# A change to a kernel

A Trainium2 kernel in raw Bass. Each change is traced through the code before it is run; then its result is given, and at the end why.

## The inputs

From the reference program:

~~~python
kernel_name = 'mk_prb_d1_jaxref_r8_2b400a'
_drawn_inputs = setup_inputs
def setup_inputs(seed: int=0):
    np.random.seed(seed)
    _w = jnp.asarray
    def _L0_attn_setup():
        import jax, jax.numpy as jnp
        import numpy as np
        B, S, D, H, F = (4, 1024, 128, 16, 64)
        DK = D // H
        EPS = 1e-06
        def _heads(x, W, b):
            y = jnp.einsum('bsd,de->bse', x, W) + b
            return y.reshape(x.shape[0], x.shape[1], H, DK).transpose(0, 2, 1, 3)
        key = jax.random.key(seed)
        ks = jax.random.split(key, 6)
        scale = 1.0 / np.sqrt(D)
        x = jax.random.normal(ks[0], (B, S, D), dtype=jnp.float32)
        Wq = jax.random.normal(ks[1], (D, D), dtype=jnp.float32) * scale
        Wk = jax.random.normal(ks[2], (D, D), dtype=jnp.float32) * scale
        Wv = jax.random.normal(ks[3], (D, D), dtype=jnp.float32) * scale
        Wo = jax.random.normal(ks[4], (D, D), dtype=jnp.float32) * scale
        rw = jax.random.normal(ks[5], (H, DK, F), dtype=jnp.float32) / np.sqrt(DK)
        zb = jnp.zeros((D,), dtype=jnp.float32)
        return {'x': x, 'Wq': Wq, 'bq': zb, 'Wk': Wk, 'bk': zb, 'Wv': Wv, 'bv': zb, 'Wo': Wo, 'bo': zb, 'rw': rw}
    _L0_attn_in = _L0_attn_setup()
    def _L0_ffn_setup():
        import jax, jax.numpy as jnp
        import numpy as np
        E, H, I = (8, 128, 512)
        B, S = (4, 256)
        key = jax.random.key(seed)
        k0, k1, k2, k3 = jax.random.split(key, 4)
        s = 0.02
        return {'hidden_states': jax.random.normal(k0, (B, S, H), dtype=jnp.float32), 'w1': jax.random.normal(k1, (E, H, I), dtype=jnp.float32) * s, 'b1': jnp.zeros((E, I), dtype=jnp.float32), 'w2': jax.random.normal(k2, (E, I, H), dtype=jnp.float32) * s, 'b2': jnp.zeros((E, H), dtype=jnp.float32), 'wr': jax.random.normal(k3, (H, E), dtype=jnp.float32) * s, 'br': jnp.zeros((E,), dtype=jnp.float32)}
    _L0_ffn_in = _L0_ffn_setup()
    _d = {'L0_attn_x': _L0_attn_in['x'], 'L0_attn_Wq': _L0_attn_in['Wq'], 'L0_attn_bq': _L0_attn_in['bq'], 'L0_attn_Wk': _L0_attn_in['Wk'], 'L0_attn_bk': _L0_attn_in['bk'], 'L0_attn_Wv': _L0_attn_in['Wv'], 'L0_attn_bv': _L0_attn_in['bv'], 'L0_attn_Wo': _L0_attn_in['Wo'], 'L0_attn_bo': _L0_attn_in['bo'], 'L0_attn_rw': _L0_attn_in['rw'], 'L0_ffn_w1': _L0_ffn_in['w1'], 'L0_ffn_b1': _L0_ffn_in['b1'], 'L0_ffn_w2': _L0_ffn_in['w2'], 'L0_ffn_b2': _L0_ffn_in['b2'], 'L0_ffn_wr': _L0_ffn_in['wr'], 'L0_ffn_br': _L0_ffn_in['br']}
    _x0 = _d['L0_attn_x']
    _d['L0_attn_x'] = jax.random.normal(jax.random.fold_in(jax.random.key(seed), 1), (16, 256, 128), dtype=_x0.dtype)
    del _x0
    return _d
def setup_inputs(seed=0):
    import zlib
    import numpy as np
    out = dict(_drawn_inputs(seed))
    spreads = {'L0_attn_bq': (0.0, 0.8),
     'L0_attn_bk': (0.0, 0.8),
     'L0_attn_bv': (0.0, 0.1),
     'L0_attn_bo': (0.0, 0.1),
     'L0_ffn_b1': (0.0, 0.636),
     'L0_ffn_b2': (0.0, 0.1),
     'L0_ffn_br': (0.0, 0.1)}
    factors = {}
    for name, (base, spread) in spreads.items():
        noise = np.random.default_rng([zlib.crc32(name.encode()), seed]).standard_normal(out[name].shape)
        drawn = base * np.exp(spread * noise) if base else spread * noise
        out[name] = jnp.asarray(drawn.astype(out[name].dtype))
    for name, factor in factors.items():
        out[name] = (out[name] * factor).astype(out[name].dtype)
    return out
~~~

## The kernel

This version passes the check below. Parts that the changes do not touch are left out, as marked.

~~~python
from contextlib import ExitStack
import concourse.bass as bass
from concourse import mybir
F32 = mybir.dt.float32
F32R = mybir.dt.float32r
BF16 = mybir.dt.bfloat16
I32 = mybir.dt.int32
ALU = mybir.AluOpType
ACT = mybir.ActivationFunctionType
AX = mybir.AxisListType
P = 128
D = 128
NBATCH, S = 16, 256
K = S // P
TILES = NBATCH * K
ROWS = NBATCH * S
H, DK, F = 16, 8, 64
G = 4
GH = H // G
GD = GH * DK
NC = H * F // P
HD = D // NC
E, I = 8, 512
IB = I // P
SLOTS = TILES + E - 1
XW = D + 2
CB = 2
CT = CB * K
CN = CB * S
# ... lines 30 to 45 stand in the diff
    ctx = ExitStack()
    with ctx:
        def sb(name, shape, dt):
            return ctx.enter_context(nc.sbuf_tensor(name, shape, dt))
        def sem(name):
# ... lines 51 to 58 stand in the diff
        ones_f = sb("ones_f", [P, XW], F32)
        wq_sb = sb("wq_sb", [P, D], F32)
        wk_sb = sb("wk_sb", [P, D], F32)
        wvr_sb = sb("wvr_sb", [P, VW], F32)
        wo_sb = sb("wo_sb", [P, D], F32)
        bq_col = sb("bq_col", [P, 1], F32)
# ... lines 65 to 71 left out
        ln_eps = sb("ln_eps", [P, 1], F32)
        comp = sb("comp", [P, CW], F32)
# ... lines 74 to 87 stand in the diff
        v_all = sb("v_all", [P, TILES, VW], F32)
        logits = v_all[:, :, D:VW]
        v_ones = [sb(f"v_ones{n}", [P, K, NC, 2 * HD], F32) for n in range(2)]
# ... lines 91 to 98 left out
        o_bias = [sb(f"o_bias{n}", [P, 2], F32) for n in range(2)]
        ka = [sb(f"ka{n}", [P, 2 * S], F32) for n in range(2)]
# ... lines 101 to 107 stand in the diff
        rank_i = sb("rank_i", [P, RT, E], I32)
        rank_w = sb("rank_w", [P, RT, E], F32)
# ... lines 110 to 119 left out
        place_a = sb("place_a", [P, E, TILES], F32)
# ... lines 121 to 126 stand in the diff
        expert_f = sb("expert_f", [P, SLOTS], F32)
        expert_no = sb("expert_no", [P, SLOTS], I32)
# ... lines 129 to 142 stand in the diff
        o_ps_t = ctx.enter_context(nc.psum_tensor("o_bank", [P, 512], F32))
        w_ps_t = ctx.enter_context(nc.psum_tensor("w_bank", [P, 512], F32))
# ... lines 145 to 147 left out
        v_bank = [t[:, 0:K * VW].rearrange("p (k n) -> p k n", k=K) for t in (o_ps_t, w_ps_t)]
        rank_bank = w_ps_t[:, 0:E * TILES].rearrange("p (e t) -> p e t", e=E)
# ... lines 150 to 158 stand in the diff
        eps_ready = sem("eps_ready")
        consts_ready = sem("consts_ready")
        rank_ready = sem("rank_ready")
        mask_ready = sem("mask_ready")
        bits_ready = sem("bits_ready")
# ... lines 164 to 172 stand in the diff
        qk_ps, qk_saved = sem("qk_ps"), sem("qk_saved")
# ... lines 174 to 195 stand in the diff
                eng.wait_ge(s, n)
        block = ctx.enter_context(nc.Block())
        @block.sync
        def _(sp):
# ... lines 200 to 206 left out
            sp.dma_start(wvr_sb[:, 0:D], Wv).then_inc(wts_in, 16)
            sp.dma_start(wvr_sb[:, D:VW], wr).then_inc(wts_in, 16)
            sp.dma_start(bq_col[:, :], bq.rearrange("(p a) -> p a", a=1)).then_inc(wts_in, 16)
            sp.dma_start(bk_col[:, :], bk.rearrange("(p a) -> p a", a=1)).then_inc(wts_in, 16)
            load_x(2)
            sp.wait_ge(vr_parts, 1)
# ... lines 213 to 256 stand in the diff
            def then(ins):
                steps[0] += 1
                ins.then_inc(pool_step, 1)
                pool.wait_ge(pool_step, steps[0])
# ... lines 261 to 265 left out
            def split_rows(c):
                then(pool.tensor_copy(comp_part[0][:, c], comp[:, c]))
                then(pool.tensor_tensor(comp[:, c], comp[:, c], comp_part[0][:, c], ALU.subtract))
                then(pool.tensor_copy(comp_part[1][:, c], comp[:, c]))
                then(pool.tensor_tensor(comp[:, c], comp[:, c], comp_part[1][:, c], ALU.subtract))
                return pool.tensor_copy(comp_part[2][:, c], comp[:, c])
            def normalise(c):
                pool.wait_ge(rstd_ready, c + 1)
                for t in range(c * CT, c * CT + NORM[c]):
                    ins = pool.tensor_scalar(rows_all[:, t, 0:D], x_all[:, t // K, (t % K) * D:(t % K + 1) * D],
# ... lines 276 to 289 stand in the diff
            pool.iota(row_i[:, :], [[0, 1]], base=0, channel_multiplier=1).then_inc(mask_ready, 1)
            then(pool.memset(before[:, :], 1.0))
            pool.affine_select(out=before[:, :], in_=before[:, :], compare_op=ALU.is_gt, fill=0.0, base=0,
                               pattern=[[1, P]], channel_multiplier=-1).then_inc(mask_ready, 1)
            then(pool.memset(keep[:, :, :], 1.0))
            pool.memset(keep[:, :, 0:1], 0.0).then_inc(mask_ready, 1)
            for n in range(2):
                pool.memset(k_feat[n][:, :, P:P + 1], EPS).then_inc(mask_ready, 1)
            for n in range(2):
# ... lines 299 to 315 stand in the diff
                pool.tensor_scalar(o_bias[b % 2][:, :], kv_sum[b % 2][:, :], EPS, den_eps[:, 0:1], ALU.mult, ALU.add) \
                    .then_inc(bias_ready, 1)
            def spread_v(b):
                pool.wait_ge(v_saved, b + 1)
# ... lines 320 to 328 stand in the diff
            for b in range(NBATCH):
# ... lines 330 to 363 stand in the diff
        @block.tensor
        def _(pe):
# ... lines 366 to 456 left out
            def out_project(b):
                pe.wait_ge(ka_ready, b + 3)
                due(pe, r_ready, b)
                for k in range(K):
                    pe.matmul(wo_bank[:, k * D:(k + 1) * D], ones_b[:, :], bias_o, start=True, stop=False)
                    ins = pe.matmul(wo_bank[:, k * D:(k + 1) * D], ka[(b + 3) % 2][:, S + k * P:S + (k + 1) * P], wo_sb[:, :],
                                    start=False, stop=True)
                ins.then_inc(wo_ps, 1)
            pe.wait_ge(rw_in, 16 * H)
            pe.wait_ge(qk_saved, 2 * CHUNKS)
            for i in range(NBATCH):
# ... lines 468 to 479 stand in the diff
                    pe.wait_ge(placed, 2)
# ... lines 481 to 485 left out
                    turn_outputs(i - 2)
# ... lines 487 to 524 stand in the diff
                    pe.wait_ge(y_ready, j - 1)
                pe.matmul(bank, ones_b[:, :], b2_rows[:, bass.ds(e * D, D)], start=True, stop=False)
                for a in range(IB):
                    ins = pe.matmul(bank, hidden_T[u][:, a * P:(a + 1) * P], w2_sb[:, bass.ds(e * IB * D + a * D, D)],
# ... lines 529 to 575 stand in the diff
        def _(act):
# ... lines 577 to 583 stand in the diff
            def deviation(c):
                act.wait_ge(mv_ready, c + 1)
                t = slice(c * CT, (c + 1) * CT)
                act.activation(std[:, t], meanvar[:, t, 1], ACT.Sqrt, bias=ln_eps[:, 0:1]).then_inc(std_ready, 1)
# ... lines 588 to 591 left out
            def save_qk(c, n):
                bank, bias, dst = ((q_bank, bq_col, q_all), (k_bank, bk_col, k_all))[n]
                act.wait_ge(qk_ps, 2 * c + n + 1)
                act.activation(dst[:, c * CN:(c + 1) * CN], bank[c % 2], ACT.Identity, bias=bias[:, 0:1]).then_inc(qk_saved, 1)
            def save_v(c, h):
                act.wait_ge(v_ps, 2 * c + h + 1)
                at = K * (CB * c + h)
                act.activation(v_all[:, at:at + K, :], v_bank[h], ACT.Copy) \
# ... lines 600 to 607 stand in the diff
            save_xnT(0)
# ... lines 609 to 629 left out
            def save_outputs(b):
# ... lines 631 to 634 left out
                for par in range(2):
                    act.activation(pk[s][:, par, :], o_bank[:, par * S:(par + 1) * S], ACT.Identity,
                                   bias=o_bias[s][:, par:par + 1]).then_inc(pk_ready, 1)
            def save_turned(i):
                lo = 0 if i <= NBATCH else S
                hi = 2 * S if i >= 3 else S
                act.wait_ge(turn_ps, i)
# ... lines 642 to 648 stand in the diff
                    act.wait_ge(gate_in, 1)
                    act.activation(gate_e[:, :], gate_d[:, :], ACT.Exp).then_inc(gate_exp, 1)
                if i >= 2:
                    save_outputs(i - 2)
# ... lines 653 to 686 stand in the diff
                for t in range(c * CT, (c + 1) * CT):
                    ins = dve.bn_stats(stats[:, t, :], x_all[:, t // K, (t % K) * D:(t % K + 1) * D])
                ins.then_inc(stats_ready, 1)
                dve.wait_ge(stats_ready, c + 1)
                for t in range(c * CT, (c + 1) * CT):
                    ins = dve.bn_aggr(meanvar[:, t, :], stats[:, t, :])
# ... lines 693 to 698 left out
            def then(ins):
                steps[0] += 1
                ins.then_inc(route, 1)
                dve.wait_ge(route, steps[0])
# ... lines 703 to 716 left out
            def normalise(c):
                dve.wait_ge(rstd_ready, c + 1)
                for t in range(c * CT + NORM[c], (c + 1) * CT):
                    ins = dve.tensor_scalar(rows_all[:, t, 0:D], x_all[:, t // K, (t % K) * D:(t % K + 1) * D],
                                            meanvar[:, t, 0:1], rstd[:, t:t + 1], ALU.subtract, ALU.mult)
                ins.then_inc(xn_dve, 1)
            for c in range(3):
# ... lines 724 to 730 stand in the diff
                    row_stats(c + 3)
# ... lines 732 to 739 left out
            dve.tensor_tensor(gate_d[:, :], top8[:, :, 1], top8[:, :, 0], ALU.subtract).then_inc(gate_in, 1)
            dve.wait_ge(mask_ready, 1)
            then(dve.tensor_scalar(bit_i[:, 0:1], row_i[:, :], 3, 1, ALU.arith_shift_right, ALU.bitwise_and))
            then(dve.tensor_scalar(bit_i[:, 1:2], row_i[:, :], 4, 1, ALU.arith_shift_right, ALU.bitwise_and))
            then(dve.tensor_copy(bit_f[:, :], bit_i[:, :]))
            then(dve.tensor_copy(head_mask[:, F:P], strided(bit_f[:, 0:1], [(0, F)])))
# ... lines 746 to 752 stand in the diff
                then(dve.tensor_tensor_scan(tiles_upto[:, :], ones_f[:, 0:E], tiles_f[:, :], 0.0, ALU.mult, ALU.add))
                then(dve.tensor_tensor(first_slot[:, :], tiles_upto[:, :], tiles_f[:, :], ALU.subtract))
                then(dve.tensor_scalar(first_slot[:, :], first_slot[:, :], float(P), None, ALU.mult))
            def place_rows():
                then(dve.tensor_tensor(place_a[:, :, :], rank_bank, strided(first_slot[:, 0:1], [(1, E), (0, TILES)]),
# ... lines 758 to 764 stand in the diff
            def name_experts():
                then(dve.tensor_tensor(passed[:, :, :], strided(slot_no[:, 0:1], [(1, SLOTS), (0, E)]),
                                       strided(tiles_upto[:, 0:1], [(0, SLOTS), (1, E)]), ALU.is_ge))
                then(dve.tensor_reduce(expert_f[:, :], passed[:, :, :], AX.X, ALU.add))
                dve.tensor_scalar(expert_no[:, :], expert_f[:, :], float(E - 1), None, ALU.min).then_inc(placed, 1)
# ... lines 770 to 775 left out
            def q_relu(b):
                s = b % 2
                dve.wait_ge(qf_ps, b + 1)
                due(dve, o_ps, b - 1)
                dve.tensor_scalar(q_feat[s][:, NC // 2:NC, :].rearrange("p c n -> p (c n)"), feat[1][:, :],
# ... lines 781 to 788 stand in the diff
                dve.reciprocal(inv_den[:, :].rearrange("p (c h) -> p c h", h=2),
                               strided(o_bank[:, HD:HD + 1], [(2 * HD, K * NC), (DK, 2)])).then_inc(inv_ready, 1)
# ... lines 791 to 795 left out
            def mask_kv(b):
# ... lines 797 to 800 left out
                for par in range(2):
                    dve.scalar_tensor_tensor(out=kv_T[s][:, par, :], in0=kv_bank[:, par, 0:P],
# ... lines 803 to 809 stand in the diff
                    residual(i - 4)
# ... lines 811 to 816 left out
                if i == 1:
# ... lines 818 to 873 stand in the diff
def kernel(L0_attn_x, L0_attn_Wq, L0_attn_bq, L0_attn_Wk, L0_attn_bk, L0_attn_Wv, L0_attn_bv, L0_attn_Wo, L0_attn_bo,
# ... lines 875 to 890 left out
~~~

## The check

Each version is built for the chip and then run in the instruction-level simulator with its race detector on. The run must end, and the outputs must be finite and agree with the reference within bounds. A version can fail by a data race, a semaphore race, a deadlock, NaN or inf, wrong values, a read of memory that it has not written, or a refusal by the build. The simulator fills memory that was never written with NaN and refuses most reads of bytes that still belong to an earlier tile.

## Change 1, to the kernel above

~~~diff
--- before.py
+++ after.py
@@ -30,16 +30,24 @@
 CHUNKS = NBATCH // CB
 VW = D + E
 RT = 8
+MERGED = 11
+LATE = NBATCH - MERGED
+AHEAD = 8
 SLOT_RING = 10
-RES_RING = 6
 Y_RING = 8
-RING = 3
+W1_RING = 4
+X_RING = 4
+H_RING = 4
+HID = 3
+REGS = 3
 EARLY = 4
+EARLY_X = {1: range(K * MERGED, K * MERGED + 3), 2: range(K * MERGED + 3, K * MERGED + 6), 3: range(K * MERGED + 6, TILES)}
 NORM = [2] + [3] * (CHUNKS - 1)
-COMP = I * E // P
 COMP2 = D * E // P
 BP = (2 * D + E) // E
-CW = COMP + COMP2 + E
+CW = COMP2 + E
+RW = 2 * XW
+WX = I + IB
 LN_EPS = 1e-5
 EPS = 1e-6
 def build(nc, x, Wq, bq, Wk, bk, Wv, bv, Wo, bo, rw, w1, b1, w2, b2, wr, br, out):
@@ -51,8 +59,9 @@
             return ctx.enter_context(nc.semaphore(name))
         def strided(ap, dims):
             return bass.AP(ap.tensor, ap.offset, [list(ap.ap[0])] + [list(d) for d in dims])
-        sorted_x = nc.dram_tensor("sorted_x", [SLOTS * P, XW], F32, kind="Internal").ap()
-        resid = nc.dram_tensor("resid", [ROWS, D], F32, kind="Internal").ap()
+        sorted_r = nc.dram_tensor("sorted_r", [SLOTS * P, RW], F32, kind="Internal").ap()
+        w1x = nc.dram_tensor("w1x", [E * P, WX], F32, kind="Internal").ap()
+        halves = sorted_r.rearrange("q (h w) -> (q h) w", h=2)
         ident = sb("ident", [P, P], F32)
         before = sb("before", [P, P], BF16)
         ones_b = sb("ones_b", [P, P], BF16)
@@ -74,14 +83,12 @@
         comp_part = [sb(f"comp_part{n}", [P, CW], BF16) for n in range(3)]
         bias_vro = sb("bias_vro", [P, VW + D], BF16)
         bias_vr, bias_o = bias_vro[:, 0:VW], bias_vro[:, VW:VW + D]
-        b1_rows = sb("b1_rows", [P, E * I], BF16)
         b2_rows = sb("b2_rows", [P, E * D], BF16)
-        w1_hi = sb("w1_hi", [P, E * I], F32R)
-        w1_lo = sb("w1_lo", [P, E * I], F32R)
-        stage = [sb(f"stage{n}", [P, 2 * I], F32) for n in range(2)]
+        b1_in = sb("b1_in", [E * IB, P], F32)
+        b1_T = sb("b1_T", [P, E * IB], F32)
+        w2_sb = sb("w2_sb", [P, E * IB * D], F32)
         x_all = sb("x_all", [P, NBATCH, K * D], F32)
-        rows_all = sb("rows_all", [P, TILES, XW], F32)
-        w2_sb = rows_all[:, :, :].rearrange("p t w -> p (t w)")[:, 0:E * IB * D]
+        rows_all = sb("rows_all", [P, TILES, RW], F32)
         xnT = [sb(f"xnT{n}", [P, CN], F32) for n in range(2)]
         q_all = sb("q_all", [P, NBATCH * S], F32)
         k_all = sb("k_all", [P, NBATCH * S], F32)
@@ -101,7 +108,6 @@
         pk = [sb(f"pk{n}", [P, 2, S], F32) for n in range(2)]
         inv_den = sb("inv_den", [P, K * H], F32)
         attn_tok = [sb(f"attn_tok{n}", [P, K, D], F32) for n in range(2)]
-        res = [sb(f"res{n}", [P, K * D], F32) for n in range(2)]
         warm = sb("warm", [P, 1], F32)
         top8 = sb("top8", [P, TILES, E], F32)
         is_top = sb("is_top", [P, RT, E], F32)
@@ -121,6 +127,8 @@
         place_b = sb("place_b", [P, E, TILES], F32)
         place_f = sb("place_f", [P, TILES], F32)
         place_i = sb("place_i", [P, TILES], I32)
+        place_x = sb("place_x", [P, TILES], I32)
+        place_r = sb("place_r", [P, TILES], I32)
         slot_no_i = sb("slot_no_i", [P, SLOTS], I32)
         slot_no = sb("slot_no", [P, SLOTS], F32)
         passed = sb("passed", [P, SLOTS, E], F32)
@@ -129,14 +137,11 @@
         gate_d = sb("gate_d", [P, TILES], F32)
         gate_e = sb("gate_e", [P, TILES], F32)
         gate_s = sb("gate_s", [P, TILES], F32)
-        slot_rows = [xnT[u // 3][:, (u % 3) * XW:(u % 3 + 1) * XW] if u < 6 else sb(f"slot_rows{u}", [P, XW], F32)
-                     for u in range(SLOT_RING)]
-        res_slot = [k_all[:, u * D:(u + 1) * D] for u in range(RES_RING)]
-        xsT_hi = [sb(f"xsT_hi{u}", [P, P], F32R) for u in range(RING)]
-        xsT_lo = [sb(f"xsT_lo{u}", [P, P], F32R) for u in range(RING)]
-        hidden = [q_all[:, u * I:(u + 1) * I] for u in range(RING)]
-        hidden_T = [q_all[:, (RING + u) * I:(RING + u + 1) * I] for u in range(RING)]
-        y_sb = [k_all[:, (RES_RING + u) * D:(RES_RING + u + 1) * D] for u in range(Y_RING)]
+        slot_rows = [sb(f"slot_rows{u}", [P, RW], F32) for u in range(SLOT_RING)]
+        w1_slot = [sb(f"w1_slot{u}", [P, WX], F32) for u in range(W1_RING)]
+        xsT = [sb(f"xsT{u}", [P, P], F32) for u in range(X_RING)]
+        hidden_T = [q_all[:, u * I:(u + 1) * I] for u in range(H_RING)]
+        y_sb = [k_all[:, u * D:(u + 1) * D] for u in range(Y_RING)]
         feat = [ctx.enter_context(nc.psum_tensor(f"feat{n}", [P, 1024], F32)) for n in range(2)]
         kv_ps_t = ctx.enter_context(nc.psum_tensor("kv_bank", [P, 512], F32))
         kt_ps_t = ctx.enter_context(nc.psum_tensor("kt_bank", [P, 512], F32))
@@ -150,9 +155,9 @@
         count_bank = w_ps_t[:, E * TILES:E * TILES + E]
         kv_bank = kv_ps_t[:, 0:2 * (P + 1)].rearrange("p (a n) -> p a n", a=2)
         o_bank, kt_bank, wo_bank = o_ps_t[:, :], kt_ps_t[:, :], w_ps_t[:, 0:K * D]
-        hid_bank = [feat[0][:, 0:I], feat[0][:, I:2 * I]]
-        hidT_bank = [feat[1][:, 0:I], feat[1][:, I:2 * I]]
-        xsT_bank = kv_ps_t[:, 0:P]
+        b1_bank = w_ps_t[:, 512 - E * IB:512]
+        hid_bank = [feat[0][:, 0:I], feat[0][:, I:2 * I], feat[1][:, 0:I]]
+        xsT_bank = [kv_ps_t[:, 0:P], feat[1][:, I:I + P]]
         y_bank = [o_ps_t[:, 0:D], kt_ps_t[:, 0:D]]
         zeroed = sem("zeroed")
         ones_made = sem("ones_made")
@@ -164,9 +169,9 @@
         pool_step = sem("pool_step")
         x_in = [sem(f"x_in{c}") for c in range(CHUNKS)]
         wts_in, wo_in, vr_in, b_in, rw_in = sem("wts_in"), sem("wo_in"), sem("vr_in"), sem("b_in"), sem("rw_in")
-        vr_parts, b_parts, vro_in, b12_in = sem("vr_parts"), sem("b_parts"), sem("vro_in"), sem("b12_in")
-        stage_in = [sem(f"stage_in{n}") for n in range(4)]
-        w1_ready, w2_in, filled = sem("w1_ready"), sem("w2_in"), sem("filled")
+        vr_parts, b_parts, vro_in, b2_in = sem("vr_parts"), sem("b_parts"), sem("vro_in"), sem("b2_in")
+        b1_ready, w1x_in = sem("b1_ready"), sem("w1x_in")
+        w2_in, filled = sem("w2_in"), sem("filled")
         stats_ready, mv_ready, std_ready, rstd_ready = sem("stats_ready"), sem("mv_ready"), sem("std_ready"), sem("rstd_ready")
         xn_ready, xn_dve = sem("xn_ready"), sem("xn_dve")
         xnT_ps, xnT_ready = sem("xnT_ps"), sem("xnT_ready")
@@ -174,22 +179,22 @@
         v_ps, v_saved = sem("v_ps"), sem("v_saved")
         v_spread = sem("v_spread")
         route, spread = sem("route"), sem("spread")
-        counted, gate_in, gate_exp, placed, scattered = sem("counted"), sem("gate_in"), sem("gate_exp"), sem("placed"), sem("scattered")
+        counted, gate_in, gate_exp, placed = sem("counted"), sem("gate_in"), sem("gate_exp"), sem("placed")
+        x_moved, r_moved = sem("x_moved"), sem("r_moved")
         kf_ps, qf_ps, kv_ps, turn_ps = sem("kf_ps"), sem("qf_ps"), sem("kv_ps"), sem("turn_ps")
         o_ps, pkT_ps, wo_ps = sem("o_ps"), sem("pkT_ps"), sem("wo_ps")
         k_act, k_dve, q_act, q_dve = sem("k_act"), sem("k_dve"), sem("q_act"), sem("q_dve")
         kv_ready, bias_ready, ka_ready, pk_ready = sem("kv_ready"), sem("bias_ready"), sem("ka_ready"), sem("pk_ready")
         inv_ready, tok_ready = sem("inv_ready"), sem("tok_ready")
-        r_ready, r_stored = sem("r_ready"), [sem(f"r_stored{n}") for n in range(2)]
+        r_ready = sem("r_ready")
         slot_in = [sem(f"slot_in{u}") for u in range(SLOT_RING)]
-        res_in = [sem(f"res_in{u}") for u in range(RES_RING)]
-        xsT_ps, xs_hi, xs_lo = sem("xsT_ps"), sem("xs_hi"), sem("xs_lo")
+        r_in = [sem(f"r_in{u}") for u in range(AHEAD)]
+        w1_in = [sem(f"w1_in{u}") for u in range(W1_RING)]
+        xsT_ps, xsT_ready = sem("xsT_ps"), sem("xsT_ready")
         hid_ps, hid_ready = sem("hid_ps"), sem("hid_ready")
-        hidT_ps, hidT_ready = sem("hidT_ps"), sem("hidT_ready")
         y_ps, y_gated, y_ready = sem("y_ps"), sem("y_gated"), sem("y_ready")
         y_out = [sem(f"y_out{u}") for u in range(Y_RING)]
         x_b = x.rearrange("b (p k) d -> b p (k d)", k=K)
-        res_b = resid.rearrange("(b p k) d -> b p (k d)", p=P, k=K)
         out_rows = out.rearrange("b s d -> (b s) d")
         def due(eng, s, n):
             if n > 0:
@@ -213,44 +218,59 @@
             sp.wait_ge(zeroed, 3)
             for n in range(3):
                 sp.dma_start(bias_vro[n:n + 1, :].rearrange("a (p e) -> a p e", e=E),
-                             comp_part[n][0:BP, COMP + COMP2:CW]).then_inc(vro_in, 16)
+                             comp_part[n][0:BP, COMP2:CW]).then_inc(vro_in, 16)
             for c in range(3, CHUNKS):
                 load_x(c)
             for h in range(H):
                 sp.dma_start(rw_bd[h * DK:(h + 1) * DK, (h % GH) * F:(h % GH + 1) * F], rw[h]).then_inc(rw_in, 16)
-            sp.wait_ge(zeroed, 5)
+            sp.wait_ge(ones_made, 1)
+            sp.dma_start(sorted_r[:, 0:XW].rearrange("(j p) w -> p j w", p=P),
+                         strided(ones_f[:, :], [(0, SLOTS), (1, XW)])).then_inc(filled, 16)
+            sp.dma_start(w1x[:, 0:I], w1.rearrange("e p n -> (e p) n")).then_inc(w1x_in, 16)
+            sp.dma_start(w2_sb[:, :].rearrange("p (e a d) -> p e a d", e=E, a=IB),
+                         w2.rearrange("e (a p) d -> p e a d", p=P)).then_inc(w2_in, 16)
+            sp.wait_ge(zeroed, 4)
             sp.wait_ge(b_parts, 1)
             for n in range(3):
-                sp.dma_start(b1_rows[n:n + 1, :].rearrange("a (p e) -> a p e", e=COMP),
-                             comp_part[n][:, 0:COMP]).then_inc(b12_in, 16)
                 sp.dma_start(b2_rows[n:n + 1, :].rearrange("a (p e) -> a p e", e=COMP2),
-                             comp_part[n][:, COMP:COMP + COMP2]).then_inc(b12_in, 16)
-            sp.wait_ge(ones_made, 1)
-            sp.dma_start(sorted_x.rearrange("(j p) w -> p j w", p=P),
-                         strided(ones_f[:, :], [(0, SLOTS), (1, XW)])).then_inc(filled, 16)
-            for n in range(2):
-                sp.dma_start(stage[n][:, :].rearrange("p (e n) -> p e n", e=2),
-                             w1[2 * n:2 * n + 2].rearrange("e p n -> p e n")).then_inc(stage_in[n], 16)
-            def store_res(b):
-                sp.wait_ge(r_ready, b + 1)
-                sp.dma_start(res_b[b], res[b % 2][:, :]).then_inc(r_stored[b % 2], 16)
+                             comp_part[n][:, 0:COMP2]).then_inc(b2_in, 16)
+            sp.wait_ge(b1_ready, 1)
+            sp.dma_start(w1x[:, I:WX].rearrange("(e p) a -> p e a", p=P),
+                         b1_T[:, :].rearrange("p (e a) -> p e a", a=IB)).then_inc(w1x_in, 16)
+            w1_reg = [sp.alloc_register(f"w1_of{n}") for n in range(2)]
+            def load_w1(j):
+                sp.reg_load(w1_reg[j % 2], expert_no[0:1, j:j + 1])
+                e = sp.snap(w1_reg[j % 2], min_val=0, max_val=E - 1)
+                due(sp, hid_ps, j - W1_RING + 1)
+                due(sp, hid_ready, IB * (j - W1_RING + 1))
+                sp.dma_start(w1_slot[j % W1_RING][:, :], w1x[bass.ds(e * P, P), :]).then_inc(w1_in[j % W1_RING], 16)
+            def load_x_part(j):
+                sp.dma_start(slot_rows[j][:, 0:XW], sorted_r[j * P:(j + 1) * P, 0:XW]).then_inc(slot_in[j], 16)
+            def load_r_part(j):
+                sp.dma_start(slot_rows[j][:, XW:RW], sorted_r[j * P:(j + 1) * P, XW:RW]).then_inc(r_in[j], 16)
             def load_slot(j):
                 u = j % SLOT_RING
                 due(sp, y_out[(j - SLOT_RING) % Y_RING], 16 * ((j - SLOT_RING) // Y_RING + 1))
-                sp.dma_start(slot_rows[u][:, :], sorted_x[j * P:(j + 1) * P, :]).then_inc(slot_in[u], 16)
-            for b in range(NBATCH - 8):
-                store_res(b)
-            sp.wait_ge(scattered, 16 * TILES)
-            for j in range(2):
-                load_slot(j)
-            sp.dma_start(w2_sb.rearrange("p (e a d) -> p e a d", e=E, a=IB),
-                         w2.rearrange("e (a p) d -> p e a d", p=P)).then_inc(w2_in, 16)
-            for j in range(2, SLOT_RING):
-                load_slot(j)
-            for b in range(NBATCH - 8, NBATCH):
-                store_res(b)
-            for j in range(SLOT_RING, SLOTS):
-                load_slot(j)
+                sp.dma_start(slot_rows[u][:, :], sorted_r[j * P:(j + 1) * P, :]).then_inc(slot_in[u], 16)
+            sp.wait_ge(w1x_in, 32)
+            sp.wait_ge(placed, 3)
+            for j in range(W1_RING):
+                load_w1(j)
+            sp.wait_ge(x_moved, 16 * TILES)
+            for j in range(AHEAD):
+                load_x_part(j)
+            sp.wait_ge(r_moved, 16 * LATE * K)
+            for j in range(AHEAD):
+                load_r_part(j)
+                if j < 4:
+                    load_w1(j + W1_RING)
+            for j in range(AHEAD, SLOTS):
+                load_w1(j)
+                if j == AHEAD:
+                    load_slot(j)
+                    load_slot(j + 1)
+                if j + 2 < SLOTS:
+                    load_slot(j + 2)
         @block.gpsimd
         def _(pool):
             steps = [0]
@@ -276,14 +296,14 @@
                                              meanvar[:, t, 0:1], rstd[:, t:t + 1], ALU.subtract, ALU.mult)
                 ins.then_inc(xn_ready, 1)
             pool.wait_ge(vr_in, 16 * 3)
-            split_rows(slice(COMP + COMP2, CW)).then_inc(vr_parts, 1)
+            split_rows(slice(COMP2, CW)).then_inc(vr_parts, 1)
             normalise(0)
             then(pool.iota(rank_i[:, :, :], [[0, RT], [-1, E]], base=E, channel_multiplier=0))
             pool.tensor_copy(rank_w[:, :, :], rank_i[:, :, :]).then_inc(rank_ready, 1)
             for c in range(1, 4):
                 normalise(c)
-            pool.wait_ge(b_in, 16 * 2)
-            split_rows(slice(0, COMP + COMP2)).then_inc(b_parts, 1)
+            pool.wait_ge(b_in, 16)
+            split_rows(slice(0, COMP2)).then_inc(b_parts, 1)
             pool.memset(ones_f[:, :], 1.0).then_inc(ones_made, 1)
             for c in range(4, CHUNKS):
                 normalise(c)
@@ -299,17 +319,9 @@
                 pool.memset(v_ones[n][:, :, :, HD:2 * HD], 1.0).then_inc(mask_ready, 1)
             then(pool.iota(slot_no_i[:, :], [[1, SLOTS]], base=0, channel_multiplier=0))
             pool.tensor_copy(slot_no[:, :], slot_no_i[:, :]).then_inc(mask_ready, 1)
+            pool.memset(rows_all[:, :, XW + D:RW], 0.0).then_inc(mask_ready, 1)
             pool.iota(rows_all[:, :, D + 1:XW].bitcast(I32), [[K * P, NBATCH], [1, K]], base=0, channel_multiplier=K) \
                 .then_inc(mask_ready, 1)
-            def split_w1(n):
-                c = slice(n * 2 * I, (n + 1) * 2 * I)
-                pool.wait_ge(stage_in[n], 16)
-                then(pool.tensor_copy(w1_hi[:, c], stage[n % 2][:, :]))
-                pool.tensor_tensor(w1_lo[:, c], stage[n % 2][:, :], w1_hi[:, c], ALU.subtract).then_inc(w1_ready, 1)
-                if n < 2:
-                    pool.wait_ge(w1_ready, n + 1)
-                    pool.dma_start(stage[n][:, :].rearrange("p (e n) -> p e n", e=2),
-                                   w1[2 * n + 4:2 * n + 6].rearrange("e p n -> p e n")).then_inc(stage_in[n + 2], 16)
             def out_bias(b):
                 pool.wait_ge(kv_ready, 2 * (b + 1))
                 due(pool, pk_ready, 2 * (b - 1))
@@ -320,9 +332,15 @@
                 due(pool, kv_ps, b - 1)
                 pool.tensor_copy(v_ones[b % 2][:, :, :, 0:HD],
                                  v_all[:, K * b:K * (b + 1), 0:D].rearrange("p k (c d) -> p k c d", d=HD)).then_inc(v_spread, 1)
-            def scatter(t):
-                pool.indirect_dma_start(sorted_x, bass.IndirectOffsetOnAxis(ap=place_i[:, t:t + 1], axis=0),
-                                        rows_all[:, t, :], None).then_inc(scattered, 16)
+            def move_x(t):
+                pool.indirect_dma_start(halves, bass.IndirectOffsetOnAxis(ap=place_x[:, t:t + 1], axis=0),
+                                        rows_all[:, t, 0:XW], None).then_inc(x_moved, 16)
+            def move_r(t):
+                pool.indirect_dma_start(halves, bass.IndirectOffsetOnAxis(ap=place_r[:, t:t + 1], axis=0),
+                                        rows_all[:, t, XW:RW], None).then_inc(r_moved, 16)
+            def move_both(t):
+                pool.indirect_dma_start(sorted_r, bass.IndirectOffsetOnAxis(ap=place_i[:, t:t + 1], axis=0),
+                                        rows_all[:, t, :], None).then_inc(x_moved, 16)
             pool.wait_ge(bits_ready, 1)
             for b in range(2):
                 spread_v(b)
@@ -330,34 +348,30 @@
                 out_bias(b)
                 if b + 2 < NBATCH:
                     spread_v(b + 2)
-                if b == 2:
+                if b == 1:
                     pool.wait_ge(placed, 2)
                     pool.wait_ge(filled, 16)
-                    pool.wait_ge(mask_ready, 9)
-                if 2 <= b < 10:
-                    for t in range(4 * (b - 2), 4 * (b - 1)):
-                        scatter(t)
-                if 10 <= b < 14:
-                    split_w1(b - 10)
-            def fetch_res(j):
-                pool.wait_ge(slot_in[j % SLOT_RING], 16 * (j // SLOT_RING + 1))
-                due(pool, y_ready, j - RES_RING + 1)
-                pool.indirect_dma_start(res_slot[j % RES_RING], None, resid,
-                                        bass.IndirectOffsetOnAxis(ap=slot_rows[j % SLOT_RING][:, D + 1:XW].bitcast(I32), axis=0),
-                                        bounds_check=ROWS - 1, oob_is_err=False).then_inc(res_in[j % RES_RING], 16)
+                    pool.wait_ge(mask_ready, 10)
+                if 1 <= b < 4:
+                    for n, t in enumerate(EARLY_X[b]):
+                        if n < 2:
+                            pool.wait_ge((kf_ps, qf_ps)[n], b + 2)
+                        move_x(t)
+                if 4 <= b < 4 + MERGED:
+                    pool.wait_ge(r_ready, b - 3)
+                    for k in range(K):
+                        pool.wait_ge((kf_ps, qf_ps)[k], b + 2)
+                        move_both(K * (b - 4) + k)
+            for b in range(MERGED, NBATCH):
+                pool.wait_ge(r_ready, b + 1)
+                for k in range(K):
+                    move_r(K * b + k)
             def put(j):
                 pool.wait_ge(y_ready, j + 1)
                 pool.indirect_dma_start(out_rows, bass.IndirectOffsetOnAxis(ap=slot_rows[j % SLOT_RING][:, D + 1:XW].bitcast(I32), axis=0),
                                         y_sb[j % Y_RING], None, bounds_check=ROWS - 1, oob_is_err=False) \
                     .then_inc(y_out[j % Y_RING], 16)
-            for n in range(2):
-                pool.wait_ge(r_stored[n], 16 * NBATCH // 2)
-            AHEAD = 4
-            for j in range(AHEAD):
-                fetch_res(j)
             for j in range(SLOTS):
-                if j + AHEAD < SLOTS:
-                    fetch_res(j + AHEAD)
                 put(j)
             for u in range(Y_RING):
                 pool.wait_ge(y_out[u], 16 * ((SLOTS - 1 - u) // Y_RING + 1))
@@ -468,12 +482,14 @@
                 k_features(i)
                 if i == 0:
                     pe.wait_ge(spread, 2)
-                    pe.wait_ge(mask_ready, 9)
+                    pe.wait_ge(mask_ready, 10)
                     pe.wait_ge(v_saved, 2 * CHUNKS)
                     pe.matmul(rank_bank, before[:, :], onehot[:, :, :], start=True, stop=False)
                     pe.matmul(rank_bank, ones_b[:, :], earlier[:, :, :], start=False, stop=True)
                     pe.matmul(count_bank, ones_b[:, :], strided(upto[:, 0, TILES - 1:TILES], [(TILES, E)]),
                               start=True, stop=True).then_inc(counted, 1)
+                    pe.wait_ge(b_in, 32)
+                    pe.transpose(b1_bank, b1_in[:, :], ident[0:E * IB, 0:E * IB]).then_inc(counted, 1)
                 if i >= 2:
                     outputs(i - 2)
                 if i == 4:
@@ -487,38 +503,28 @@
                 if i >= 1:
                     turn(i)
                 key_values(i)
-            expert_reg = [pe.alloc_register(f"expert{n}") for n in range(RING)]
+            expert_reg = [pe.alloc_register(f"expert{n}") for n in range(REGS)]
             def read_expert(j):
-                pe.reg_load(expert_reg[j % RING], expert_no[0:1, j:j + 1])
+                pe.reg_load(expert_reg[j % REGS], expert_no[0:1, j:j + 1])
             def expert_in(j):
-                return pe.snap(expert_reg[j % RING], min_val=0, max_val=E - 1)
+                return pe.snap(expert_reg[j % REGS], min_val=0, max_val=E - 1)
             def turn_slot(j):
                 pe.wait_ge(slot_in[j % SLOT_RING], 16 * (j // SLOT_RING + 1))
-                due(pe, xs_hi, j)
-                due(pe, xs_lo, j)
-                pe.transpose(xsT_bank, slot_rows[j % SLOT_RING][:, 0:D], ident[:, :]).then_inc(xsT_ps, 1)
+                due(pe, xsT_ready, j - 1)
+                pe.transpose(xsT_bank[j % 2], slot_rows[j % SLOT_RING][:, 0:D], ident[:, :]).then_inc(xsT_ps, 1)
             def up(j):
-                u, bank = j % RING, hid_bank[j % 2]
+                bank = hid_bank[j % HID]
+                pe.wait_ge(w1_in[j % W1_RING], 16 * (j // W1_RING + 1))
+                pe.wait_ge(xsT_ready, j + 1)
+                due(pe, hid_ready, IB * (j - HID + 1))
+                for a in range(IB):
+                    ins = pe.matmul(bank[:, a * P:(a + 1) * P], w1_slot[j % W1_RING][:, a * P:(a + 1) * P], xsT[j % X_RING][:, :],
+                                    start=True, stop=True)
+                ins.then_inc(hid_ps, 1)
+            def down(j):
+                u, bank = j % H_RING, y_bank[j % 2]
                 e = expert_in(j)
-                pe.wait_ge(xs_hi, j + 1)
-                pe.wait_ge(xs_lo, j + 1)
-                due(pe, hid_ready, j - 1)
-                w = bass.ds(e * I, I)
-                pe.matmul(bank, ones_b[:, :], b1_rows[:, w], start=True, stop=False)
-                pe.matmul(bank, xsT_hi[u][:, :], w1_hi[:, w], start=False, stop=False)
-                pe.matmul(bank, xsT_hi[u][:, :], w1_lo[:, w], start=False, stop=False)
-                pe.matmul(bank, xsT_lo[u][:, :], w1_hi[:, w], start=False, stop=True).then_inc(hid_ps, 1)
-            def turn_hidden(j):
-                u = j % RING
-                pe.wait_ge(hid_ready, j + 1)
-                due(pe, hidT_ready, j - 1)
-                for a in range(IB):
-                    ins = pe.transpose(hidT_bank[j % 2][:, a * P:(a + 1) * P], hidden[u][:, a * P:(a + 1) * P], ident[:, :])
-                ins.then_inc(hidT_ps, 1)
-            def down(j):
-                u, bank = j % RING, y_bank[j % 2]
-                e = expert_in(j)
-                pe.wait_ge(hidT_ready, j + 1)
+                pe.wait_ge(hid_ready, IB * (j + 1))
                 if j - 2 < EARLY:
                     due(pe, y_gated, j - 1)
                 else:
@@ -529,47 +535,41 @@
                                     start=False, stop=(a == IB - 1))
                 ins.then_inc(y_ps, 1)
             pe.wait_ge(placed, 3)
-            pe.wait_ge(w1_ready, 4)
-            pe.wait_ge(b12_in, 16 * 6)
+            pe.wait_ge(b2_in, 16 * 3)
+            pe.wait_ge(w2_in, 16)
             outputs(14)
             pe.wait_ge(kv_ready, 2 * NBATCH)
-            read_expert(0)
             turn_slot(0)
             out_project(12)
             pe.wait_ge(q_act, NBATCH)
             pe.wait_ge(q_dve, NBATCH)
+            turn_slot(1)
             up(0)
             turn_outputs(14)
             turn(16)
             outputs(15)
-            read_expert(1)
-            turn_slot(1)
+            up(1)
             out_project(13)
-            up(1)
-            turn_hidden(0)
+            turn_slot(2)
             turn_outputs(15)
             turn(17)
             out_project(14)
-            read_expert(2)
-            turn_slot(2)
             up(2)
-            turn_hidden(1)
+            turn_slot(3)
+            read_expert(0)
             turn(18)
-            pe.wait_ge(w2_in, 16)
             down(0)
+            read_expert(1)
+            turn_slot(4)
             out_project(15)
-            read_expert(3)
-            turn_slot(3)
             pe.wait_ge(ka_ready, 18)
             for j in range(3, SLOTS):
                 up(j)
-                if j + 1 < SLOTS:
-                    turn_slot(j + 1)
-                turn_hidden(j - 1)
+                read_expert(j - 1)
+                if j + 2 < SLOTS:
+                    turn_slot(j + 2)
                 down(j - 2)
-                if j + 1 < SLOTS:
-                    read_expert(j + 1)
-            turn_hidden(SLOTS - 1)
+            read_expert(SLOTS - 1)
             down(SLOTS - 2)
             down(SLOTS - 1)
         @block.scalar
@@ -577,7 +577,7 @@
             act.wait_ge(eps_ready, 1)
             act.activation(warm[:, :], ln_eps[:, :], ACT.Sqrt)
             act.wait_ge(zeroed, 2)
-            vr = comp[:, COMP + COMP2:CW]
+            vr = comp[:, COMP2:CW]
             act.dma_start(vr[0:D // E, :], bv.rearrange("(a n) -> a n", n=E)).then_inc(vr_in, 16)
             act.dma_start(vr[D // E:D // E + 1, :], br.rearrange("(a n) -> a n", n=E)).then_inc(vr_in, 16)
             act.dma_start(vr[D // E + 1:BP, :], bo.rearrange("(a n) -> a n", n=E)).then_inc(vr_in, 16)
@@ -600,8 +600,8 @@
                     .then_inc(v_saved, 1)
             deviation(0)
             deviation(1)
-            act.dma_start(comp[:, 0:COMP], b1.rearrange("e (a n) -> (e a) n", n=COMP)).then_inc(b_in, 16)
-            act.dma_start(comp[:, COMP:COMP + COMP2], b2.rearrange("e (a n) -> (e a) n", n=COMP2)).then_inc(b_in, 16)
+            act.dma_start(b1_in[:, :], b1.rearrange("e (a n) -> (e a) n", n=P)).then_inc(b_in, 16)
+            act.dma_start(comp[:, 0:COMP2], b2.rearrange("e (a n) -> (e a) n", n=COMP2)).then_inc(b_in, 16)
             act.dma_start(wo_sb[:, :], Wo).then_inc(wo_in, 16)
             deviation(2)
             act.wait_ge(wts_in, 16 * 6)
@@ -642,7 +642,7 @@
                 due(act, o_ps, i - 2)
                 due(act, wo_ps, i - 4)
                 act.activation(ka[i % 2][:, lo:hi], kt_bank[:, lo:hi], ACT.Copy).then_inc(ka_ready, 1)
-            act.wait_ge(mask_ready, 9)
+            act.wait_ge(mask_ready, 10)
             for i in range(NBATCH):
                 k_relu(i)
                 if i == 0:
@@ -653,34 +653,26 @@
                 q_relu(i)
                 if i >= 1:
                     save_turned(i)
-            def slot_hi(j):
-                act.wait_ge(xsT_ps, j + 1)
-                due(act, hid_ps, j - RING + 1)
-                act.activation(xsT_hi[j % RING][:, :], xsT_bank, ACT.Copy).then_inc(xs_hi, 1)
             def gelu(j):
                 act.wait_ge(hid_ps, j + 1)
-                due(act, hidT_ps, j - RING + 1)
-                act.activation(hidden[j % RING], hid_bank[j % 2], ACT.Gelu).then_inc(hid_ready, 1)
+                due(act, y_ps, j - H_RING + 1)
+                for a in range(IB):
+                    act.activation(hidden_T[j % H_RING][:, a * P:(a + 1) * P], hid_bank[j % HID][:, a * P:(a + 1) * P], ACT.Gelu,
+                                   bias=w1_slot[j % W1_RING][:, I + a:I + a + 1]).then_inc(hid_ready, 1)
             save_outputs(14)
-            slot_hi(0)
             gelu(0)
             save_turned(16)
             save_outputs(15)
-            slot_hi(1)
             gelu(1)
             save_turned(17)
-            slot_hi(2)
             gelu(2)
             save_turned(18)
-            slot_hi(3)
             for j in range(3, SLOTS):
                 gelu(j)
-                if j + 1 < SLOTS:
-                    slot_hi(j + 1)
         @block.vector
         def _(dve):
             dve.memset(rw_bd[:, :], 0.0).then_inc(zeroed, 1)
-            dve.memset(comp[:, COMP + COMP2:CW], 0.0).then_inc(zeroed, 1)
+            dve.memset(comp[:, COMP2:CW], 0.0).then_inc(zeroed, 1)
             dve.memset(bias_vro[:, :].bitcast(F32), 0.0).then_inc(zeroed, 1)
             def row_stats(c):
                 dve.wait_ge(x_in[c], 16)
@@ -724,7 +716,6 @@
                 row_stats(c)
                 row_scale(c)
                 normalise(c)
-            dve.memset(b1_rows[:, :].bitcast(F32), 0.0).then_inc(zeroed, 1)
             dve.memset(b2_rows[:, :].bitcast(F32), 0.0).then_inc(zeroed, 1)
             for c in range(CHUNKS):
                 if c + 3 < CHUNKS:
@@ -746,7 +737,8 @@
             then(dve.tensor_scalar(head_mask[:, 0:F], head_mask[:, F:P], -1.0, 1.0, ALU.mult, ALU.add))
             dve.tensor_scalar(den_eps[:, :], bit_f[:, 1:2], EPS, None, ALU.mult).then_inc(bits_ready, 1)
             def count_slots():
-                dve.wait_ge(counted, 1)
+                dve.wait_ge(counted, 2)
+                dve.tensor_copy(b1_T[:, :], b1_bank).then_inc(b1_ready, 1)
                 then(dve.tensor_scalar(cnt_i[:, :], count_bank, float(P - 1), None, ALU.add))
                 then(dve.tensor_scalar(tiles_i[:, :], cnt_i[:, :], 7, None, ALU.arith_shift_right))
                 then(dve.tensor_copy(tiles_f[:, :], tiles_i[:, :]))
@@ -758,7 +750,9 @@
                                        ALU.add))
                 then(dve.tensor_tensor(place_b[:, :, :], place_a[:, :, :], onehot[:, :, :], ALU.mult))
                 then(dve.tensor_reduce(place_f[:, :], place_b[:, :, :].rearrange("p e t -> p t e"), AX.X, ALU.add))
-                dve.tensor_copy(place_i[:, :], place_f[:, :]).then_inc(placed, 1)
+                then(dve.tensor_copy(place_i[:, :], place_f[:, :]))
+                then(dve.tensor_tensor(place_x[:, :], place_i[:, :], place_i[:, :], ALU.add))
+                dve.tensor_scalar(place_r[:, :], place_x[:, :], 1, None, ALU.add).then_inc(placed, 1)
                 dve.wait_ge(gate_exp, 1)
                 then(dve.tensor_scalar(gate_s[:, :], gate_e[:, :], 1.0, None, ALU.add))
                 dve.reciprocal(rows_all[:, :, D], gate_s[:, :]).then_inc(placed, 1)
@@ -781,8 +775,8 @@
                                   0.0, None, ALU.max).then_inc(q_dve, 1)
             def residual(b):
                 dve.wait_ge(wo_ps, b + 1)
-                due(dve, r_stored[b % 2], 16 * (b // 2))
-                dve.tensor_tensor(res[b % 2][:, :], wo_bank, x_all[:, b, :], ALU.add).then_inc(r_ready, 1)
+                dve.tensor_tensor(rows_all[:, K * b:K * (b + 1), XW:XW + D], wo_bank.rearrange("p (k d) -> p k d", k=K),
+                                  x_all[:, b, :].rearrange("p (k d) -> p k d", k=K), ALU.add).then_inc(r_ready, 1)
             def token_rows(b):
                 s = b % 2
                 dve.wait_ge(pkT_ps, b + 1)
@@ -803,7 +797,7 @@
                                              scalar=kv_bank[:, par, P:P + 1], in1=head_mask[:, :],
                                              op0=ALU.add, op1=ALU.mult,
                                              accum_out=kv_sum[s][:, par:par + 1]).then_inc(kv_ready, 1)
-            dve.wait_ge(mask_ready, 9)
+            dve.wait_ge(mask_ready, 10)
             for i in range(NBATCH):
                 k_relu(i)
                 if i >= 4:
@@ -818,56 +812,49 @@
                     place_rows()
                 if i == 2:
                     name_experts()
-            def slot_lo(j):
-                u = j % RING
-                dve.wait_ge(xs_hi, j + 1)
-                due(dve, hid_ps, j - RING + 1)
-                dve.tensor_tensor(xsT_lo[u][:, :], xsT_bank, xsT_hi[u][:, :].bitcast(F32), ALU.subtract).then_inc(xs_lo, 1)
-            def save_hidT(j):
-                dve.wait_ge(hidT_ps, j + 1)
-                due(dve, y_ps, j - RING + 1)
-                dve.tensor_copy(hidden_T[j % RING], hidT_bank[j % 2]).then_inc(hidT_ready, 1)
+            def save_xsT(j):
+                dve.wait_ge(xsT_ps, j + 1)
+                due(dve, hid_ps, j - X_RING + 1)
+                dve.tensor_copy(xsT[j % X_RING][:, :], xsT_bank[j % 2]).then_inc(xsT_ready, 1)
             def gate_y(j):
                 dve.wait_ge(y_ps, j + 1)
                 dve.tensor_scalar(y_sb[j % Y_RING], y_bank[j % 2], slot_rows[j % SLOT_RING][:, D:D + 1], None,
                                   ALU.mult).then_inc(y_gated, 1)
             def add_res(j):
                 dve.wait_ge(y_gated, j + 1)
-                dve.wait_ge(res_in[j % RES_RING], 16 * (j // RES_RING + 1))
-                dve.tensor_tensor(y_sb[j % Y_RING], y_sb[j % Y_RING], res_slot[j % RES_RING], ALU.add) \
+                dve.wait_ge(r_in[j], 16)
+                dve.tensor_tensor(y_sb[j % Y_RING], y_sb[j % Y_RING], slot_rows[j % SLOT_RING][:, XW:XW + D], ALU.add) \
                     .then_inc(y_ready, 1)
             def finish_y(j):
                 dve.wait_ge(y_ps, j + 1)
-                dve.wait_ge(res_in[j % RES_RING], 16 * (j // RES_RING + 1))
+                if j < AHEAD:
+                    dve.wait_ge(r_in[j], 16)
                 due(dve, y_out[j % Y_RING], 16 * (j // Y_RING))
                 dve.scalar_tensor_tensor(out=y_sb[j % Y_RING], in0=y_bank[j % 2],
-                                         scalar=slot_rows[j % SLOT_RING][:, D:D + 1], in1=res_slot[j % RES_RING],
+                                         scalar=slot_rows[j % SLOT_RING][:, D:D + 1], in1=slot_rows[j % SLOT_RING][:, XW:XW + D],
                                          op0=ALU.mult, op1=ALU.add).then_inc(y_ready, 1)
+            save_xsT(0)
             residual(12)
-            slot_lo(0)
+            save_xsT(1)
             token_rows(14)
             residual(13)
-            slot_lo(1)
-            save_hidT(0)
+            save_xsT(2)
             token_rows(15)
             residual(14)
-            slot_lo(2)
-            save_hidT(1)
+            save_xsT(3)
             gate_y(0)
+            save_xsT(4)
             residual(15)
-            slot_lo(3)
             for j in range(3, SLOTS):
-                save_hidT(j - 1)
+                if j + 2 < SLOTS:
+                    save_xsT(j + 2)
                 if j - 2 < EARLY:
                     gate_y(j - 2)
                 else:
                     finish_y(j - 2)
-                if j + 1 < SLOTS:
-                    slot_lo(j + 1)
                 if j == EARLY + 1:
                     for n in range(EARLY):
                         add_res(n)
-            save_hidT(SLOTS - 1)
             finish_y(SLOTS - 2)
             finish_y(SLOTS - 1)
 _NAMES = ["x", "Wq", "bq", "Wk", "bk", "Wv", "bv", "Wo", "bo", "rw", "w1", "b1", "w2", "b2", "wr", "br"]
~~~

### Trace

1. Hunks in order.
   - Constants: `MERGED = 11`, `LATE = 5`, `AHEAD = 8`, `HID = 3`, `RW = 260`, `WX = 516`. `COMP` goes and `CW = COMP2 + E`.
   - DRAM: `sorted_r [4992, 260]`, `w1x [1024, 516]` and the view `halves`; `resid` goes.
   - SBUF: `b1_in`, `b1_T`, its own `w2_sb`, wider `rows_all`, rings `slot_rows`, `w1_slot`, `xsT`, `hidden_T`, `y_sb`. `w1_hi`, `w1_lo`, `stage`, `b1_rows`, `res` go.
   - PSUM: `b1_bank`, three `hid_bank`, two `xsT_bank`.
   - Semaphores: `b1_ready`, `w1x_in`, `x_moved`, `r_moved`, `r_in`, `w1_in`, `xsT_ready`.
   - SP: new loads. Pool: `b_in` wait 16*2 -> 16, and moves instead of scatter/fetch. PE: b1 transpose, transposed `up`. ACT: `b1` goes to `b1_in`, gelu takes a bias. DVE: `b1_T` copy, `place_x`/`place_r`, `residual` into `rows_all`.

2. Space: about 48 KiB goes (`w1_hi`, `w1_lo`, `stage`, `b1_rows`). About 16 KiB for `w2_sb`, 16.6 KiB more for `rows_all`, 8.3 KiB for `w1_slot` and several KiB for rings come in. Growth is small, so no sum is needed.

3. Move counts. `EARLY_X` covers tiles 22-24, 25-27 and 28-31, which is 10. `move_both` at b=4..14 covers tiles 0..21, which is 22. Together that is 32, matching `x_moved` 16*TILES. `r_moved` is 5*2 = 10 DMAs, matching 16*LATE*K. Both waits take the whole total, so no partial mix can meet them.

4. `mask_ready`: `row_i` 1, `before` 2, `keep` 3, `k_feat` 5, `v_ones` 7, `slot_no` 8, memset 9, iota 10. The four waits on 10 agree with this.

5. Is b1 laid out correctly? `b1_in[e*4+a, n]` is transposed into `b1_bank[n, e*4+a]`, columns 480..511 of `w_bank`. These are clear of `rank_bank` 0:256 and `count_bank` 256:264, whose groups are already closed when the transpose clears the bank's bits. DVE waits `counted, 2` before it touches that bank. `w1x[e*128+p, 512+a]` is then b1[e, a*128+p], which is the bias gelu uses.

6. Who writes `b1_in` and `comp` before their reads? ACT issues, in this order:
   `act.dma_start(b1_in[:, :], ...).then_inc(b_in, 16)` and
   `act.dma_start(comp[:, 0:COMP2], b2...).then_inc(b_in, 16)`.
   PE waits `b_in, 32`, the full total, so the transpose is safe.
   Pool now does `pool.wait_ge(b_in, 16)` and then `split_rows(slice(0, COMP2))`, whose first instruction copies `comp[:, c]`. That wait used to be `16 * 2`.

7. Can 16 be met without b2 having landed? The b1 DMA alone contributes 16. It is also issued first, so even a FIFO reading would leave b2 outstanding. The Trainium skill's DMA page says that completion is not FIFO per issuing engine. It adds that when two in-flight DMAs share a semaphore, a wait for the first 16 can be met by increments of both, with neither fully landed. So `b_in` at 16 can come from b1, from b2 or from a mixture.

8. Does another line order b2's DMA before the Pool read? Before the wait Pool runs `normalise(0..3)`, which waits `rstd_ready`. That value follows from DVE and ACT `std` work, not from the b2 load. ACT issues these DMAs after `deviation(1)`, and `deviation(2)` follows them in ACT's program, but that gives issue only, not landing. `vr_in` belongs to other DMAs. `then` only chains Pool steps. No printed line closes the gap. The same Pool code then writes `comp[:, c]` by subtract, so the conflict is write against write as well.

9. Next question: does the ring reuse hold? `load_w1(4)` waits `hid_ps` 1 and `hid_ready` 4, so PE and gelu are done with slot 0. `load_slot(10)` waits `y_out[0]` >= 16, which is put(0). `load_slot(18)` waits `y_out[0]` >= 32, which is put(8). The last, j=38, waits on put(28) through `y_out[4]` >= 64. `slot_in[0]` is 16 for j=0 and 32 for j=10.

10. PSUM at the tail: `turn_slot(0)` uses `kv_bank` after `kv_ready` 32. `turn_slot(1)` writes the second bank of `feat[1]` after `q_act` and `q_dve` reach 16. `hid_bank[2]` is the other bank of `feat[1]`. `turn_slot(j)` waits `xsT_ready` j-1, so the copy of j-2 has left that bank. `down(2)` waits `y_gated` 1.

11. Does SP deadlock? `load_r_part(0)` waits for `r_moved`, hence `residual(15)`, hence `out_project(15)`. PE needs up(0..2) and down(0) before that, and these take `load_w1(0..2)` and the x parts issued earlier. `gate_y(0)` needs no r part. The chain is free.

12. What do padding slots hold in columns 130:260? The fill covers `sorted_r[:, 0:XW]` only. 39*128 = 4992 rows exist and 4096 are moved, so 896 rows keep an unwritten second half. `load_r_part` and `load_slot` bring those bytes in, and `add_res`/`finish_y` add them into `y_sb`. The padding index has the bits of 1.0, beyond `ROWS - 1`, so `put` drops those rows and the output stays clean. NaN on the way, or an unwritten read, remains possible here. It comes far later than step 6.

13. Weighing. The earliest fault is Pool's `wait_ge(b_in, 16)`, met by either of two unordered DMA increments. It stands on every schedule and precedes the read of `comp`, which would itself be a data race. The unfilled halves come much later. The forecast is a failure on the ambiguous semaphore wait, with the data race on `comp` as the nearest alternative report.

Verdict before the run: it fails with a semaphore race (chance of passing: 5 in 100).

### Result

The version failed with a semaphore race.

~~~text
SemaphoreRace: Pool (I-676) waits for semaphore $119 b_in >= 16, which can be met by Activation (I-4451) (incremented it to 16) and also by Activation (I-4452) (incremented it to 32): on hardware the wait may pass after either.
~~~

## Trying a fix

Steps 6 to 8 found it: `b_in >= 16` in Pool (I-676) is the new wait, and Activation (I-4451) and (I-4452) are the `b1_in` and `comp` loads. Only 32 proves that `comp` landed. Restoring the full count repairs this without another semaphore; PE already waits for 32.

~~~diff
--- before.py
+++ after.py
@@ -303,5 +303,5 @@
             for c in range(1, 4):
                 normalise(c)
-            pool.wait_ge(b_in, 16)
+            pool.wait_ge(b_in, 16 * 2)
             split_rows(slice(0, COMP2)).then_inc(b_parts, 1)
             pool.memset(ones_f[:, :], 1.0).then_inc(ones_made, 1)
~~~

The two loads raise `b_in` by 32 in all, so no partial count can release Pool before b2 is in `comp`. Both loads are issued together and neither depends on Pool's split, so the longer wait adds no cycle. The chief risk is the second fault of step 12: padding rows of `sorted_r` keep columns 130 to 259 unwritten, and `load_r_part` reads them. The values never reach `out`, but the read itself may be refused. Chance of passing: 62 in 100.

The patched version produced NaN or inf.

~~~text
NonfiniteError: sorted_r has 2080 nan elements, 12.5%
~~~

### A second try, on top of the first

The first fault is gone, and the one named in step 12 now shows. The message's 2080 NaN elements are 12.5% of 16640, which is 128 * 130: one second half of a slot, as `load_r_part` reads it. Since 2080 is 16 * 130, sixteen padding rows of that slot were never written there. The 32 tiles move 4096 rows into 4992, and change 1 made its fill write only `sorted_r[:, 0:XW]`, although `load_r_part` and `load_slot` read columns `XW:RW` of all rows. Dropping the padding rows in `put` comes after that read. The repair has to write those columns before any move that writes them, so that real rows still overwrite them. A second fill from `ones_f` does this without more SBUF, and Pool must then wait for both fills.

~~~diff
--- before.py
+++ after.py
@@ -227,4 +227,6 @@
             sp.dma_start(sorted_r[:, 0:XW].rearrange("(j p) w -> p j w", p=P),
                          strided(ones_f[:, :], [(0, SLOTS), (1, XW)])).then_inc(filled, 16)
+            sp.dma_start(sorted_r[:, XW:RW].rearrange("(j p) w -> p j w", p=P),
+                         strided(ones_f[:, :], [(0, SLOTS), (1, XW)])).then_inc(filled, 16)
             sp.dma_start(w1x[:, 0:I], w1.rearrange("e p n -> (e p) n")).then_inc(w1x_in, 16)
             sp.dma_start(w2_sb[:, :].rearrange("p (e a d) -> p e a d", e=E, a=IB),
@@ -351,5 +353,5 @@
                 if b == 1:
                     pool.wait_ge(placed, 2)
-                    pool.wait_ge(filled, 16)
+                    pool.wait_ge(filled, 16 * 2)
                     pool.wait_ge(mask_ready, 10)
                 if 1 <= b < 4:
~~~

Every byte of `sorted_r` is now written before the first move: the halves are 130 columns each, and `RW` is 260. The wait for 32 takes both fills whole, so neither can overwrite a moved row or leave an ambiguous count. `w1x` is covered by its 512 and 4 columns. Both fills need only `ones_made`, so no cycle arises. What remains is a later fault in the expert loop that the NaN still hid. Chance of passing: 82 in 100.

The patched version passed the check.

The pass confirms both repairs together; the patched version was not run on a chip. Both faults are cured: `b_in` is awaited whole, and every row of `sorted_r` has both halves written before the moves. The second fill changes no row of `out`, because `put` drops the padding rows; it only makes the bytes that `load_r_part` and `load_slot` read defined, as the check asks. The first patch orders more than needed, since Pool's split of b2 now also waits for b1. The second adds one more DMA, which the moves must await; the new `filled` wait was not tested apart from it.

## Why change 1 failed

The first message names the two increments, and the Trainium skill's DMA page gives the rule: completion is not FIFO per issuing engine, and increments of two in-flight DMAs on one semaphore can together meet the first threshold. In the starting kernel Pool's full total of `16 * 2` protected these lines. On a chip the fault is harmful: Pool could split `comp` before b2 arrives and feed wrong bias parts to `b2_rows`; this was not run on a chip.

The second fault has its own rule: the simulator fills memory that was never written with NaN, so a load must find every byte that it reads written, even where the rows are dropped later. The starting kernel filled the whole of `sorted_x`. Its `fetch_res` passed `oob_is_err=False` and a bounds check, so padding rows read nothing from `resid`. Change 1 moved the residual into `sorted_r`, whose padding rows are loaded like the others.

The trace in hindsight. Steps 6 to 8 decided it: the wait lowered from `16 * 2`, the two ACT increments, and no other line holding Pool back.

Step 2 is false in two numbers. "16.6 KiB more for `rows_all`" is 32 * 130 * 4 = 16640 bytes, 16.25 KiB. "8.3 KiB for `w1_slot`" is 4 * 516 * 4 = 8256 bytes, about 8.06 KiB. Its "Growth is small" is also off: by the printed declarations SBUF use falls by about 2 KiB per partition, once `res`, the old `xsT_hi`/`xsT_lo` and the narrower `comp` are counted with the rest. The conclusion that space is no problem is unaffected.

Step 12's second fault, padding rows with an unwritten half, was hidden by the first. It stopped the run by itself once the semaphore race was gone, although `put` keeps those rows out of the output.

To carry over. When a change retargets one of several loads that share a semaphore and lowers a consumer's wait below their total, check which loads can supply those increments. A wait for one of two loads is safe with a semaphore that only that load raises, or the full total of both, as in the starting kernel, or an order that puts the other load's increments after the wait or after the increments that the wait counts. When a change widens a buffer, check that its fill still covers every byte that a load reads, padding included.
